# A change to a kernel

A Trainium2 kernel in raw Bass. Each change is traced through the code before it is run; then its result is given, and at the end why.

## The inputs

From the reference program:

~~~python
kernel_name = 'mk_flamingo_gated_d1_seqx_r8_4f330a'
~~~

The reference program's inputs, by name, type and shape:

~~~text
x: float32 [4, 256, 256]
ctx_1024: float32 [4, 64, 128]
mask_BxS2_bf1: bool [4, 64]
g_xattn: float32 [1]
g_ffn: float32 [1]
L0_xattn_Wq: float32 [256, 2048]
L0_xattn_Wk: float32 [128, 1024]
L0_xattn_Wv: float32 [128, 1024]
L0_xattn_Wo: float32 [2048, 256]
L0_ffn_gate_w: float32 [4, 256]
L0_ffn_w1: float32 [4, 512, 256]
L0_ffn_w3: float32 [4, 512, 256]
L0_ffn_w2: float32 [4, 256, 512]
L0_ffn_sw1: float32 [256, 256]
L0_ffn_sw3: float32 [256, 256]
L0_ffn_sw2: float32 [256, 256]
~~~

## The kernel

This version passes the check below. Parts that the changes do not touch are left out, as marked.

~~~python
import math
from contextlib import ExitStack
import concourse.bass as bass
from concourse import mybir
F32 = mybir.dt.float32
F32R = mybir.dt.float32r
BF16 = mybir.dt.bfloat16
I32 = mybir.dt.int32
U32 = mybir.dt.uint32
U8 = mybir.dt.uint8
ALU = mybir.AluOpType
ACT = mybir.ActivationFunctionType
AX = mybir.AxisListType
P = 128
NB, T, D = 4, 256, 256
S, DV = 64, 128
NH, NG, HD = 16, 8, 128
KD = D // P
NT = NB * T // P
TPB = T // P
NE, H, HS = 4, 512, 256
JE, JS = H // P, HS // P
NM = JS + NE * JE
SW = NH * S
# ... lines 25 to 31 stand in the diff
RS = 4
SCALE = float(HD) ** -0.5
EPS = 1e-5
MASKED = 1e30
HALVES = [(0, 4), (4, 8)]
GROUPS = [(0, 4), (4, 8)]
FIRST = (2 * 4 * P - NE * (P - 1) + P - 1) // P
# ... lines 39 to 41 left out
    eng.wait_ge(sem, n)
def build(nc, x, ctxT_kv0, mask, gates, kvq, wo, gwT, ffn, ident_c, before_c, out):
    with ExitStack() as ctx:
        def sb(name, shape, dt=F32):
# ... lines 46 to 55 stand in the diff
        PT_hi = sb("PT_hi", [P, NG, P], F32R)
        PT_lo = sb("PT_lo", [P, NG, P], F32R)
        w_hi = sb("w_hi", [P, JS, FFC], F32R)
        w_lo = sb("w_lo", [P, JS, FFC], F32R)
        raw = sb("raw", [P, RS, FFC])
        probs = sb("probs", [P, TPB, SW])
        xn0 = sb("xn0", [P, TPB, D])
        xn2 = sb("xn2", [P, 2, D])
        ident = sb("ident", [P, P])
        before = sb("before", [P, NE * NE])
        mask_u8 = sb("mask_u8", [P, NB * S], U8)
        bias = sb("bias", [P, NB * S], F32R)
        onerow = sb("onerow", [P, P], F32R)
        anyvalid = sb("anyvalid", [P, NB])
        tga = sb("tga", [P, NB])
        gates_sb = sb("gates_sb", [P, 2])
        tg = sb("tg", [P, 2])
        gw_sb = sb("gw_sb", [P, KD * NE])
        gw = sb("gw", [P, KD, 2 * NE], F32R)
# ... lines 75 to 85 left out
        mhalf = sb("mhalf", [P, NT])
        euler = sb("euler", [P, NT * NE])
        mx = sb("mx", [P, TPB, NH])
        den = sb("den", [P, TPB, NH])
        rcp = sb("rcp", [P, TPB, NH])
        logits = sb("logits", [P, NT, NE])
        lmax = sb("lmax", [P, NT])
        lsub = sb("lsub", [P, NT, NE])
        lexp = sb("lexp", [P, NT, NE])
# ... lines 95 to 107 left out
        hit = sb("hit", [P, NT * NE, NJ], BF16)
        val = sb("val", [P, NT * NE, 5], BF16)
        iota_j = sb("iota_j", [P, P])
        iota_i = sb("iota_i", [P, NBLK])
# ... lines 112 to 123 left out
        warm = sb("warm", [P, 1])
        past = sb("past", [P, NBLK, NE])
        pskip = sb("pskip", [P, NBLK, NE])
        csum = sb("csum", [P, NBLK])
        col = sb("col", [P, NBLK], I32)
        exp_of = sb("exp_of", [P, NBLK], I32)
        tok_tab = sb("tok_tab", [P, NCOL], U32)
# ... lines 131 to 156 stand in the diff
        raw_wo = probs[:, 0, :].rearrange("p (s n) -> p s n", s=2)
        VT = probs[:, 1, 0:2 * NB * S].rearrange("p (s n) -> p s n", s=2)
        ctx_kv0 = probs[:, 1, 2 * NB * S:2 * NB * S + NB * S + 2 * HD]
        ctx_sb = ctx_kv0[:, 0:NB * S]
# ... lines 161 to 164 left out
        x2d = nc.dram_tensor("x2d", (NT * P, D), F32, kind="Internal").ap()
# ... lines 166 to 169 left out
        sh_ps, sd_ps = bankQ[:, 0, 0:HS], bankQ[:, 1, 0:D]
        turn_ps = bankS[:, 0, :]
        y_acc = bankS[:, 1, 0:D]
        pv_acc = [{NT - 3: bankP[:, 0, 0:D], NT - 2: bankP[:, 1, 0:D]}.get(n, y_acc) for n in range(NT)]
# ... lines 174 to 176 left out
        tab_ps = bankR[:, 1, 128:128 + NE * 5 * NJ].rearrange("p (e v j) -> p e v j", e=NE, v=5)
# ... lines 178 to 193 left out
        sc_ps, mx_ok, sub_ok, exp_ok = sem("sc_ps"), sem("mx_ok"), sem("sub_ok"), sem("exp_ok")
        den_ok, rcp_ok, p_ok = sem("den_ok"), sem("rcp_ok"), sem("p_ok")
        pt_ps, pt_hi, pt_lo = sem("pt_ps"), sem("pt_hi"), sem("pt_lo")
        pv_ps, x1_ok, st2, mv2_ok = sem("pv_ps"), sem("x1_ok"), sem("st2"), sem("mv2_ok")
# ... lines 198 to 202 left out
        lsub_ok, lexp_ok, keep_ok, place_done = sem("lsub_ok"), sem("lexp_ok"), sem("keep_ok"), sem("place_done")
        lists, route, spot_ok, sel_ok, comb_ok, wpart = sem("lists"), sem("route"), sem("spot_ok"), sem("sel_ok"), sem("comb_ok"), sem("wpart")
# ... lines 205 to 217 left out
        def by_head(ap):
            return ap.rearrange("p (h s) -> p h s", s=S)
        def xtile(n):
            return x_sb[:, bass.ds(n * D, D)]
# ... lines 222 to 225 left out
        def _(sp):
# ... lines 227 to 233 left out
            def load_ffn(m):
                if m >= RS:
                    sp.wait_ge(wf_lo, m - RS + 1)
                s = (m + 2) % RS
                sp.dma_start(raw[:, s, :], ffn[m]).then_inc(ffn_ld[s], 16)
            def store_x2(n):
                sp.wait_ge(xn2_ok, n + 1)
                sp.dma_start(x2d[cols(n), :], xn2[:, n % 2, :]).then_inc(x2_st[n % 2], 16)
# ... lines 242 to 252 left out
            sp.dma_start(x_sb[:, :].rearrange("p (t d) -> p t d", d=D), x.rearrange("(t p) d -> p t d", p=P)).then_inc(x_ld, 16)
# ... lines 254 to 260 left out
            load_ffn(0)
            load_ffn(1)
            sp.wait_ge(wq_lo, NG)
# ... lines 264 to 274 stand in the diff
                sp.dma_start(out[cols(n), :], xtile(n)).then_inc(base_st, 16)
            sp.wait_ge(base_st, 16 * NT)
            sp.wait_ge(y_add, 16 * NBLK)
        @block.tensor
        def _(pe):
            def keys_values(g, s, n):
                if isinstance(g, int) and g == 0:
                    pe.wait_ge(ctx_ld, 16)
                    w = ctx_kv0[:, NB * S:]
# ... lines 284 to 287 left out
                pe.matmul(bankP[:, s, 0:NB * S], w[:, 0:HD], ctx_sb[:, :], start=True, stop=True)
                pe.matmul(bankP[:, s, NB * S:], w[:, HD:], ctx_sb[:, :], start=True, stop=True).then_inc(kv_ps, 1)
            def query_side(g, s):
                pe.wait_ge(kv_sb, g + 1)
                pe.wait_ge(wq_lo, g + 1)
                for hh in range(2):
                    wait(pe, a_lo, (g - 1) * 2 + hh + 1)
                    for k in range(KD):
                        c = hh * D + k * P
                        mm = split3(pe, bankQ[:, hh, k * D:(k + 1) * D], w_hi[:, s, c:c + P], w_lo[:, s, c:c + P],
                                    KT_hi[:, s, :], KT_lo[:, s, :], True, True)
                    mm.then_inc(a_ps, 1)
            def output_side(g, s, n):
                pe.wait_ge(wo_ld[s], (n + 1) * 16)
                for pair in range(2):
                    wait(pe, vo_lo, (g - 1) * 2 + pair + 1)
                    for r in range(2):
                        b = pair * 2 + r
                        for hh in range(2):
                            mm = pe.matmul(bankR[hh * S:(hh + 1) * S, pair, r * D:(r + 1) * D], VT[:, s, b * S:(b + 1) * S],
                                           raw_wo[:, s, hh * D:(hh + 1) * D], start=True, stop=True)
# ... lines 309 to 317 left out
            def turn_x(b):
                pe.wait_ge(xn_ok, (b + 1) * TPB)
                wait(pe, xt_lo, b)
                for par in range(TPB):
                    for k in range(KD):
                        c = (par * KD + k) * P
                        mm = pe.transpose(turn_ps[:, c:c + P], xn0[:, par, k * P:(k + 1) * P], ident[:, :])
                mm.then_inc(xt_ps, 1)
            def scores_half(n, hf):
                b = n // TPB
                acc = scores_ps[n % 2][:, hf, :]
                pe.matmul(acc, onerow[:, :], bias[:, b * S:(b + 1) * S].unsqueeze(1).to_broadcast([P, NH // 2, S]),
                          start=True, stop=False)
                for k in range(KD):
                    mm = split3(pe, acc, xT_hi[:, k, cols(n)], xT_lo[:, k, cols(n)],
                                A_hi[:, k, b, hf * 512:(hf + 1) * 512], A_lo[:, k, b, hf * 512:(hf + 1) * 512],
                                False, k == KD - 1)
                return mm
            def scores(n):
                pe.wait_ge(xt_lo, n // TPB + 1)
                wait(pe, sub_ok, n - 1)
                scores_half(n, 0)
                scores_half(n, 1).then_inc(sc_ps, 1)
# ... lines 341 to 347 left out
            def attend(n, q):
# ... lines 349 to 353 left out
                for g in range(q * NG // 2, (q + 1) * NG // 2):
                    mm = split3(pe, pv_acc[n], PT_hi[:, g, :], PT_lo[:, g, :], VO_hi[:, n // TPB, g, :], VO_lo[:, n // TPB, g, :],
                                g == 0, g == NG - 1)
                if q == 1:
                    mm.then_inc(pv_ps, 1)
# ... lines 359 to 461 left out
            def turn_hidden(i):
                pe.wait_ge(h_gate, i + 1)
                wait(pe, h_lo, i)
                for j in range(JE):
                    mm = pe.transpose(hid_ps[:, j * P:(j + 1) * P], hid_f[:, i % 2, j * P:(j + 1) * P], ident[:, :])
                mm.then_inc(h_ps, 1)
            def down_block(i, e):
                pe.wait_ge(h_lo, i + 1)
                wait(pe, y_ok, i)
                hi = e_hi[:, bass.ds(e, 1), :].rearrange("p a (j c) -> p (a j) c", c=FFC)
                lo = e_lo[:, bass.ds(e, 1), :].rearrange("p a (j c) -> p (a j) c", c=FFC)
                for j in range(JE):
                    o = slice(j * P, (j + 1) * P)
                    mm = split3(pe, y_acc, hT_hi[:, i % 2, o], hT_lo[:, i % 2, o], hi[:, j, UPC:FFC], lo[:, j, UPC:FFC],
                                j == 0, j == JE - 1)
                mm.then_inc(y_ps, 1)
# ... lines 478 to 495 left out
            scores_half(0, 1).then_inc(sc_ps, 1)
# ... lines 497 to 561 left out
            for i in range(NBLK):
                if i + 1 < NBLK:
                    turn_block(i + 1)
# ... lines 565 to 582 stand in the diff
            def split_wq(g, s, n):
                act.wait_ge(kvq_ld[s], (n + 1) * 16)
                wait(act, a_ps, (g - 1) * 2)
                act.copy(w_hi[:, s, 0:2 * D], raw_kvq[:, s, 2 * HD:KVQ]).then_inc(wq_hi, 1)
            def split_k(g, s):
                act.wait_ge(kv_ps, g + 1)
                act.copy(KT_hi[:, s, :], bankP[:, s, 0:NB * S]).then_inc(k_hi, 1)
            def evict_query_side(g):
                for hh in range(2):
                    act.wait_ge(a_ps, g * 2 + hh + 1)
                    act.copy(A_hi[:, :, :, bass.ds(g * 2 * S + hh * S, S)],
                             bankQ[:, hh, :].rearrange("p (k b s) -> p k b s", k=KD, b=NB)).then_inc(a_hi, 1)
            def evict_output_side(g):
                for pair in range(2):
                    act.wait_ge(vo_ps, g * 2 + pair + 1)
                    act.copy(VO_hi[:, pair * 2:pair * 2 + 2, bass.ds(g, 1), :].rearrange("p b a n -> p b (a n)"),
# ... lines 599 to 609 left out
            def normal_x(b):
                wait(act, xt_ps, b)
                for n in range(b * TPB, (b + 1) * TPB):
                    act.activation(xn0[:, n % TPB, :], xtile(n), ACT.Identity, bias=mrneg[:, n:n + 1],
                                   scale=rstd[:, n:n + 1]).then_inc(xn_ok, 1)
            def split_x(b):
                act.wait_ge(xt_ps, b + 1)
                act.copy(xT_hi[:, :, b * TPB * P:(b + 1) * TPB * P].rearrange("p k (t n) -> p t k n", n=P),
                         turn_ps.rearrange("p (t k n) -> p t k n", t=TPB, k=KD)).then_inc(xt_hi, 1)
            def exponent(n):
                act.wait_ge(sub_ok, n + 1)
                act.activation(probs[:, n % 2, :], probs[:, n % 2, :], ACT.Exp, scale=SCALE).then_inc(exp_ok, 1)
# ... lines 622 to 631 left out
            def split_x2(n):
                act.wait_ge(x2_ps, n + 1)
                act.copy(xT_hi[:, :, cols(n)], turn_ps[:, 0:D].rearrange("p (k n) -> p k n", k=KD)).then_inc(x2_hi, 1)
            def split_w(m):
                s = (m + 2) % RS
                act.wait_ge(ffn_ld[s], (m // RS + 1) * 16)
                if m < JS:
                    act.wait_ge(a_ps, 2 * NG)
# ... lines 640 to 646 stand in the diff
                act.wait_ge(s_up, n + 1)
                wait(act, s_ps, n - 1)
                act.activation(s_hid[:, n % 2, :], su_ps[n % 2][:, 0:HS], ACT.Silu).then_inc(s_silu, 1)
            def shared_split(n):
                act.wait_ge(s_ps, n + 1)
                wait(act, s_dn, n - 1)
                act.copy(sT_hi[:, n % 2, :], sh_ps).then_inc(s_hi, 1)
            def shared_out(n):
                act.wait_ge(s_dn, n + 1)
                wait(act, xf_ok, n - 1)
                act.activation(s_y[:, n % 2, :], sd_ps, ACT.Copy, scale=tg[:, 1:2]).then_inc(s_out, 1)
            def split_block(i):
                act.wait_ge(g_ps, i + 1)
                wait(act, u_ps, 2 * (i - 1))
                act.copy(gT_hi[:, i % 2, :], turn_ps[:, 0:D]).then_inc(g_hi, 1)
            def silu_block(i):
                act.wait_ge(u_ps, 2 * i + 1)
                wait(act, h_ps, i - 1)
                act.activation(hid_f[:, i % 2, :], up_ps[i % 2][:, 0, :], ACT.Silu).then_inc(h_silu, 1)
            def split_hidden(i):
                act.wait_ge(h_ps, i + 1)
                wait(act, y_ps, i - 1)
                act.copy(hT_hi[:, i % 2, :], hid_ps).then_inc(h_hi, 1)
            def column_of(i):
                if i in (0, FIRST):
                    act.wait_ge(list_ok, 1 if i == 0 else 2)
                return act.value_load(col[0:1, i:i + 1], min_val=0, max_val=(NE * NJ if i < FIRST else NCOL) - 1)
            def out_block(i, c):
                act.wait_ge(y_ps, i + 1)
                if i in (0, FIRST):
                    act.wait_ge(wgt_ok, 1 if i == 0 else 2)
                wait(act, y_add, 16 * (i - 3))
                act.activation(y_blk[:, i % 4, :], y_acc, ACT.Copy,
                               scale=(wgt_first if i < FIRST else wgt_tab)[:, bass.ds(c, 1)]).then_inc(y_ok, 1)
# ... lines 681 to 685 left out
            act.copy(gw[:, :, 0:NE], gw_sb[:, :].rearrange("p (k e) -> p k e", k=KD)).then_inc(gwhi_ok, 1)
# ... lines 687 to 698 left out
            split_w(0)
            for hf, ready, done in ((0, sub_half, exp_half), (1, sub_ok, exp_ok)):
                act.wait_ge(ready, 1)
                act.activation(first_tile[:, hf, :], first_tile[:, hf, :], ACT.Exp, scale=SCALE).then_inc(done, 1)
                if hf == 0:
                    split_x(1)
            split_w(1)
# ... lines 706 to 709 left out
            split_p(0, 1)
            split_x(2)
            exponent(2)
# ... lines 713 to 758 stand in the diff
            shared_out(NT - 2)
            shared_out(NT - 1)
            c = [column_of(0)]
            for i in range(NBLK):
# ... lines 763 to 776 stand in the diff
            def split_kv(g, s):
                dve.wait_ge(k_hi, g + 1)
                dve.tensor_tensor(KT_lo[:, s, :], bankP[:, s, 0:NB * S], KT_hi[:, s, :].bitcast(F32), ALU.subtract)
                wait(dve, vo_ps, (g - 1) * 2)
                dve.tensor_copy(VT[:, s, :], bankP[:, s, NB * S:]).then_inc(kv_sb, 1)
            def evict_query_side(g):
                for hh in range(2):
                    dve.wait_ge(a_hi, g * 2 + hh + 1)
                    o = bass.ds(g * 2 * S + hh * S, S)
                    dve.tensor_tensor(A_lo[:, :, :, o], bankQ[:, hh, :].rearrange("p (k b s) -> p k b s", k=KD, b=NB),
                                      A_hi[:, :, :, o].bitcast(F32), ALU.subtract).then_inc(a_lo, 1)
            def evict_output_side(g):
                for pair in range(2):
                    dve.wait_ge(vo_hi, g * 2 + pair + 1)
                    dve.tensor_tensor(VO_lo[:, pair * 2:pair * 2 + 2, bass.ds(g, 1), :].rearrange("p b a n -> p b (a n)"),
                                      bankR[:, pair, :].rearrange("p (b n) -> p b n", b=2),
                                      VO_hi[:, pair * 2:pair * 2 + 2, bass.ds(g, 1), :].rearrange("p b a n -> p b (a n)").bitcast(F32),
# ... lines 794 to 803 left out
            def mask_row():
# ... lines 805 to 808 left out
                dve.tensor_reduce(anyvalid[:, :], mask_f[:, :].rearrange("p (b s) -> p b s", s=S), AX.X, ALU.max).then_inc(prep, 1)
            def split_x(b):
                dve.wait_ge(xt_hi, b + 1)
                for par in range(TPB):
                    o = cols(b * TPB + par)
                    ins = dve.tensor_tensor(xT_lo[:, :, o], turn_ps[:, par * D:(par + 1) * D].rearrange("p (k n) -> p k n", k=KD),
                                            xT_hi[:, :, o].bitcast(F32), ALU.subtract)
                ins.then_inc(xt_lo, 1)
            def by_head_ps(n):
                return scores_ps[n % 2][:, :, :].rearrange("p a (h s) -> p (a h) s", s=S)
            def maximum(n):
                dve.wait_ge(sc_ps, n + 1)
                dve.tensor_reduce(mx[:, n % 2, :], by_head_ps(n), AX.X, ALU.max).then_inc(mx_ok, 1)
            def less_max(n):
                dve.wait_ge(mx_ok, n + 1)
                wait(dve, pt_ps, 2 * (n - 1))
                dve.tensor_tensor(by_head(probs[:, n % 2, :]), by_head_ps(n), mx[:, n % 2, :].unsqueeze(2).to_broadcast([P, NH, S]),
# ... lines 826 to 847 left out
            def add_attention(n):
                dve.wait_ge(pv_ps, n + 1)
                b = n // TPB
# ... lines 851 to 857 left out
            def split_x2(n):
                dve.wait_ge(x2_hi, n + 1)
                dve.tensor_tensor(xT_lo[:, :, cols(n)], turn_ps[:, 0:D].rearrange("p (k n) -> p k n", k=KD),
                                  xT_hi[:, :, cols(n)].bitcast(F32), ALU.subtract).then_inc(x2_lo, 1)
# ... lines 862 to 864 left out
            def shared_gate(n):
                dve.wait_ge(s_silu, n + 1)
                dve.tensor_tensor(s_hid[:, n % 2, :], su_ps[n % 2][:, HS:2 * HS], s_hid[:, n % 2, :], ALU.mult).then_inc(s_gate, 1)
            def shared_split(n):
                dve.wait_ge(s_hi, n + 1)
                dve.tensor_tensor(sT_lo[:, n % 2, :], sh_ps, sT_hi[:, n % 2, :].bitcast(F32), ALU.subtract).then_inc(s_lo, 1)
            def choose(h):
                t0, t1 = GROUPS[h]
                k, nt = h * 10, t1 - t0
                lg = logits[:, t0:t1, :]
                def pairs(ap):
                    return ap[:, t0:t1, :].rearrange("p t (e j) -> p t e j", e=NE)
                dve.wait_ge(lg_rd, t1)
                dve.wait_ge(made_ok, 2)
                dve.tensor_reduce(lmax[:, t0:t1], lg, AX.X, ALU.max).then_inc(route, 1)
                dve.tensor_tensor(pairs(gt), lg.unsqueeze(2).to_broadcast([P, nt, NE, NE]),
                                  lg.unsqueeze(3).to_broadcast([P, nt, NE, NE]), ALU.is_gt).then_inc(route, 1)
                dve.tensor_tensor(pairs(eq), lg.unsqueeze(2).to_broadcast([P, nt, NE, NE]),
                                  lg.unsqueeze(3).to_broadcast([P, nt, NE, NE]), ALU.is_equal).then_inc(route, 1)
                dve.wait_ge(route, k + 1)
                dve.tensor_tensor(lsub[:, t0:t1, :], lg, lmax[:, t0:t1].unsqueeze(2).to_broadcast([P, nt, NE]),
                                  ALU.subtract).then_inc(lsub_ok, 1)
                dve.wait_ge(route, k + 3)
                dve.tensor_tensor(eq[:, t0:t1, :], eq[:, t0:t1, :], before[:, :].unsqueeze(1).to_broadcast([P, nt, NE * NE]),
                                  ALU.mult).then_inc(route, 1)
                dve.wait_ge(route, k + 4)
                dve.tensor_tensor(gt[:, t0:t1, :], gt[:, t0:t1, :], eq[:, t0:t1, :], ALU.add).then_inc(route, 1)
                dve.wait_ge(route, k + 5)
                dve.tensor_reduce(rank[:, t0:t1, :], pairs(gt), AX.X, ALU.add).then_inc(route, 1)
                dve.wait_ge(route, k + 6)
                dve.tensor_scalar(keep16[:, t0:t1, :], rank[:, t0:t1, :], 2.0, None, ALU.is_lt).then_inc(keep_ok, 1)
                dve.tensor_scalar(rest[:, t0:t1, :], rank[:, t0:t1, :], 2.0, None, ALU.is_ge).then_inc(wpart, 1)
                dve.tensor_scalar(keep[:, t0:t1, :], rank[:, t0:t1, :], 2.0, tg[:, 1:2], ALU.is_lt, ALU.mult).then_inc(wpart, 1)
                dve.wait_ge(wpart, h * 8 + 1)
                dve.tensor_tensor(rest[:, t0:t1, :], rest[:, t0:t1, :], from_end[:, t0:t1].unsqueeze(2).to_broadcast([P, nt, NE]),
                                  ALU.mult).then_inc(wpart, 1)
            def settle(h):
                t0, t1 = GROUPS[h]
                a, z = t0 * NE, t1 * NE
                k = h * 10 + 6
                dve.wait_ge(place_done, h + 1)
                dve.wait_ge(wpart, h * 8 + 3)
                dve.tensor_tensor(place[:, a:z].rearrange("p (t e) -> p t e", e=NE), place_ps[h][:, t0:t1, :], rest[:, t0:t1, :],
                                  ALU.add).then_inc(route, 1)
                dve.tensor_scalar(count_i[:, :], count_ps[h], float(h * (P - 1)), None, ALU.add).then_inc(settled, 1)
                dve.wait_ge(route, k + 1)
                dve.tensor_scalar(slot[:, a:z], place[:, a:z], P - 1, None, ALU.bitwise_and).then_inc(route, 1)
                dve.tensor_scalar(blk[:, a:z], place[:, a:z], 7, None, ALU.logical_shift_right).then_inc(route, 1)
            def spots(h, t0, t1):
                a, z = t0 * NE, t1 * NE
                dve.wait_ge(route, h * 10 + 9)
                dve.tensor_tensor(spot[:, a:z, :], iota_j[:, :].unsqueeze(1).to_broadcast([P, z - a, P]),
                                  slot[:, a:z].unsqueeze(2).to_broadcast([P, z - a, P]), ALU.is_equal).then_inc(spot_ok, 1)
            def select(h):
                a, z = GROUPS[h][0] * NE, GROUPS[h][1] * NE
                n = z - a
                dve.tensor_tensor(hit[:, a:z, :], iota_j[:, 0:NJ].unsqueeze(1).to_broadcast([P, n, NJ]),
                                  blk[:, a:z].unsqueeze(2).to_broadcast([P, n, NJ]), ALU.is_equal).then_inc(route, 1)
                dve.wait_ge(route, h * 10 + 10)
                dve.wait_ge(spot_ok, 2 * h + 2)
                dve.tensor_tensor(sel[:, a:z, :, :], hit[:, a:z, :].unsqueeze(2).to_broadcast([P, n, 2, NJ]),
                                  val[:, a:z, 0:2].unsqueeze(3).to_broadcast([P, n, 2, NJ]), ALU.mult).then_inc(sel_ok, 1)
            def weigh(h):
                t0, t1 = GROUPS[h]
                a, z = t0 * NE, t1 * NE
                n, k = z - a, h * 8 + 3
                dve.wait_ge(lexp_ok, h + 1)
                dve.tensor_reduce(lsum[:, t0:t1], lexp[:, t0:t1, :], AX.X, ALU.add).then_inc(wpart, 1)
                dve.wait_ge(wpart, k + 1)
                dve.reciprocal(lrcp[:, t0:t1], lsum[:, t0:t1]).then_inc(wpart, 1)
                dve.wait_ge(wpart, k + 2)
                dve.tensor_tensor(lexp[:, t0:t1, :], lexp[:, t0:t1, :], lrcp[:, t0:t1].unsqueeze(2).to_broadcast([P, t1 - t0, NE]),
                                  ALU.mult).then_inc(wpart, 1)
                dve.wait_ge(wpart, k + 3)
                dve.tensor_tensor(comb[:, a:z].rearrange("p (t e) -> p t e", e=NE), lexp[:, t0:t1, :], keep[:, t0:t1, :],
                                  ALU.mult).then_inc(wpart, 1)
                dve.wait_ge(wpart, k + 4)
                dve.tensor_copy(val[:, a:z, 2], comb[:, a:z]).then_inc(wpart, 1)
                dve.wait_ge(wpart, k + 5)
                dve.tensor_tensor(cres[:, a:z], comb[:, a:z], val[:, a:z, 2], ALU.subtract).then_inc(comb_ok, 1)
                dve.wait_ge(comb_ok, h * 3 + 1)
                dve.tensor_copy(val[:, a:z, 3], cres[:, a:z]).then_inc(comb_ok, 1)
                dve.wait_ge(comb_ok, h * 3 + 2)
                dve.tensor_tensor(val[:, a:z, 4], cres[:, a:z], val[:, a:z, 3], ALU.subtract).then_inc(comb_ok, 1)
                dve.wait_ge(comb_ok, h * 3 + 3)
                dve.tensor_tensor(selw[:, a:z, :, :], hit[:, a:z, :].unsqueeze(2).to_broadcast([P, n, 3, NJ]),
                                  val[:, a:z, 2:5].unsqueeze(3).to_broadcast([P, n, 3, NJ]), ALU.mult).then_inc(selw_ok, 1)
            def list_first():
# ... lines 953 to 957 left out
                dve.tensor_scalar(full_end[:, 1:], blk_end[:, 1:], float(FIRST), None, ALU.min).then_inc(lists, 1)
                dve.wait_ge(lists, 3)
                dve.tensor_tensor(taken[:, 0:NE], full_end[:, 1:], full_end[:, 0:NE], ALU.subtract).then_inc(lists, 1)
                dve.tensor_tensor(past[:, 0:FIRST, :], iota_i[:, 0:FIRST].unsqueeze(2).to_broadcast([P, FIRST, NE]),
                                  full_end[:, 1:].unsqueeze(1).to_broadcast([P, FIRST, NE]), ALU.is_ge).then_inc(lists, 1)
                dve.wait_ge(lists, 4)
                dve.tensor_scalar(skip[:, :], taken[:, 0:NE], -1.0, float(NJ), ALU.mult, ALU.add).then_inc(lists, 1)
                dve.tensor_tensor(ahead[:, :], taken[:, 1:], taken[:, 0:NE], ALU.subtract).then_inc(lists, 1)
                list_end(0, FIRST, 0.0, 7)
            def list_rest():
                dve.wait_ge(settled, 2)
                dve.tensor_scalar(nblk[:, :], count_i[:, :], 7, None, ALU.logical_shift_right).then_inc(lists, 1)
                dve.wait_ge(lists, 11)
                dve.tensor_tensor(left[:, :], nblk[:, :], taken[:, 0:NE], ALU.subtract).then_inc(lists, 1)
                dve.wait_ge(lists, 12)
                dve.tensor_tensor_scan(blk_end[:, 1:], ones4[:, :], left[:, :], 0.0, ALU.mult, ALU.add).then_inc(lists, 1)
                dve.scalar_tensor_tensor(skip[:, :], ahead[:, :], float(NJ), left[:, :], ALU.add, ALU.subtract).then_inc(lists, 1)
                dve.wait_ge(lists, 13)
                n = NBLK - FIRST
                dve.tensor_tensor(past[:, FIRST:, :], iota_i[:, 0:n].unsqueeze(2).to_broadcast([P, n, NE]),
                                  blk_end[:, 1:].unsqueeze(1).to_broadcast([P, n, NE]), ALU.is_ge).then_inc(lists, 1)
                list_end(FIRST, NBLK, taken[:, 0:1], 15)
# ... lines 980 to 990 left out
            def read_tokens(h):
                dve.wait_ge(tok_ps, h + 1)
                with nc.allow_low_precision("small whole numbers"):
                    dve.tensor_reduce(tok_tab[:, 0:NE * NJ].rearrange("p (e j) -> p e j", e=NE),
                                      tab_ps[:, :, 0:2, :].rearrange("p e v j -> p e j v"), AX.X, ALU.add).then_inc(tokt_ok, 1)
                dve.wait_ge(tokt_ok, h + 1)
            def read_weights(h):
                dve.wait_ge(wgt_ps, h + 1)
                dve.tensor_reduce((wgt_first, wgt_tab)[h][:, 0:NE * NJ].rearrange("p (e j) -> p e j", e=NE),
                                  tab_ps[:, :, 2:5, :].rearrange("p e v j -> p e j v"), AX.X, ALU.add).then_inc(wgt_ok, 1)
            def tokens_of(i):
                c = dve.value_load(col[0:1, i:i + 1], min_val=0, max_val=NCOL - 1)
                dve.tensor_copy(tok[:, i:i + 1], tok_tab[:, bass.ds(c, 1)]).then_inc(tok_ok, 1)
            def split_block(i):
                dve.wait_ge(g_hi, i + 1)
                dve.tensor_tensor(gT_lo[:, i % 2, :], turn_ps[:, 0:D], gT_hi[:, i % 2, :].bitcast(F32), ALU.subtract).then_inc(g_lo, 1)
            def gate_block(i):
                dve.wait_ge(h_silu, i + 1)
                dve.wait_ge(u_ps, 2 * i + 2)
                dve.tensor_tensor(hid_f[:, i % 2, :], up_ps[i % 2][:, 1, :], hid_f[:, i % 2, :], ALU.mult).then_inc(h_gate, 1)
            def split_hidden(i):
                dve.wait_ge(h_hi, i + 1)
                dve.tensor_tensor(hT_lo[:, i % 2, :], hid_ps, hT_hi[:, i % 2, :].bitcast(F32), ALU.subtract).then_inc(h_lo, 1)
# ... lines 1014 to 1019 left out
            dve.memset(wgt_tab[:, NE * NJ:], 0.0)
# ... lines 1021 to 1041 left out
            for hf, ready, mx_done, sub_done in ((0, sc_half, mx_half, sub_half), (1, sc_ps, mx_ok, sub_ok)):
# ... lines 1043 to 1046 left out
                dve.tensor_tensor(by_head(first_tile[:, hf, :]), by_head_ps(0)[:, h, :],
                                  mx[:, 0, h].unsqueeze(2).to_broadcast([P, NH // 2, S]), ALU.subtract).then_inc(sub_done, 1)
# ... lines 1049 to 1059 left out
            dve.tensor_tensor(gw[:, :, NE:], gw_sb[:, :].rearrange("p (k e) -> p k e", k=KD), gw[:, :, 0:NE].bitcast(F32), ALU.subtract).then_inc(gwlo_ok, 1)
# ... lines 1061 to 1082 left out
            for n in range(2, 6):
# ... lines 1084 to 1086 left out
                split_x2(n - 2)
# ... lines 1088 to 1096 left out
            split_x2(4)
# ... lines 1098 to 1102 left out
            choose(0)
            split_p(7, 1)
            split_x2(5)
            add_attention(6)
            statistics(6)
# ... lines 1108 to 1128 stand in the diff
            read_tokens(0)
            tokens_of(0)
            tokens_of(1)
            shared_gate(4)
            shared_split(3)
            tokens_of(2)
            tokens_of(3)
# ... lines 1136 to 1172 stand in the diff
            def split_wq(g, s):
                pool.wait_ge(wq_hi, g + 1)
                pool.tensor_tensor(w_lo[:, s, 0:2 * D], raw_kvq[:, s, 2 * HD:KVQ], w_hi[:, s, 0:2 * D].bitcast(F32),
                                   ALU.subtract).then_inc(wq_lo, 1)
            def finish_x(h):
                t0, t1 = HALVES[h]
                pool.wait_ge(vare_ok, h + 1)
                pool.tensor_tensor(rstd[:, t0:t1], vare[:, t0:t1], mhalf[:, t0:t1], ALU.pow).then_inc(rstd_ok, 1)
                pool.wait_ge(rstd_ok, h + 1)
                pool.tensor_tensor(mrneg[:, t0:t1], mneg[:, t0:t1], rstd[:, t0:t1], ALU.mult).then_inc(mrneg_ok, 1)
            def normal_p(n):
                pool.wait_ge(rcp_ok, n + 1)
                pool.tensor_tensor(by_head(probs[:, n % 2, :]), by_head(probs[:, n % 2, :]),
                                   rcp[:, n % 2, :].unsqueeze(2).to_broadcast([P, NH, S]), ALU.mult).then_inc(p_ok, 1)
            def scale_x2(n):
# ... lines 1188 to 1190 left out
                pool.tensor_tensor(rstd2[:, n:n + 1], vare2[:, n:n + 1], mhalf[:, n:n + 1], ALU.pow).then_inc(rstd2_ok, 1)
                pool.wait_ge(rstd2_ok, n + 1)
                pool.tensor_scalar(mrneg2[:, n:n + 1], mv2[:, n * 2:n * 2 + 1], -1.0, rstd2[:, n:n + 1], ALU.mult, ALU.mult).then_inc(mrneg2_ok, 1)
            def split_w(m):
                pool.wait_ge(wf_hi, m + 1)
                if m < JS:
# ... lines 1197 to 1203 stand in the diff
                t0, t1 = GROUPS[h]
                pool.wait_ge(lsub_ok, h + 1)
                pool.tensor_tensor(lexp[:, t0:t1, :], euler[:, t0 * NE:t1 * NE].rearrange("p (t e) -> p t e", e=NE),
                                   lsub[:, t0:t1, :], ALU.pow).then_inc(lexp_ok, 1)
            def add_shared(n):
                pool.wait_ge(s_out, n + 1)
                pool.tensor_tensor(xtile(n), xtile(n), s_y[:, n % 2, :], ALU.add).then_inc(xf_ok, 1)
            def gather(i):
                if i == 0:
                    for s in range(2):
                        pool.wait_ge(x2_st[s], 64)
                pool.wait_ge(tok_ok, i + 1)
                wait(pool, g_ps, i - 3)
                pool.indirect_dma_start(out=x_blk[:, i % 4, :], out_offset=None, in_=x2d[:, :],
                                        in_offset=bass.IndirectOffsetOnAxis(ap=tok[:, i:i + 1], axis=0),
                                        bounds_check=NT * P - 1).then_inc(gx_ld[i % 4], 16)
# ... lines 1220 to 1229 left out
            pool.iota(iota_i[:, :], [[1, NBLK]], base=0, channel_multiplier=0, allow_small_or_imprecise_dtypes=True)
# ... lines 1231 to 1233 left out
            pool.iota(tok_tab[:, NE * NJ:], [[0, NE - 1]], base=0, channel_multiplier=1)
# ... lines 1235 to 1244 left out
                    split_wq(it * 2 + s, s)
            finish_x(1)
            split_w(0)
# ... lines 1248 to 1287 stand in the diff
    import concourse.bacc as bacc
    from concourse import mybir as _mybir
    from concourse.bass_utils import run_bass_kernel_spmd
    a = np.asarray
    kv = [a(w).reshape(DV, NG, HD).transpose(1, 0, 2) for w in (L0_xattn_Wk, L0_xattn_Wv)]
    ctxT = a(ctx_1024).transpose(2, 0, 1).reshape(DV, NB * S)
    wqT = a(L0_xattn_Wq).reshape(D, NG, 2, HD).transpose(1, 3, 2, 0).reshape(NG, HD, 2 * D)
    wo = a(L0_xattn_Wo).reshape(NG, 2, HD, D).transpose(0, 2, 1, 3).reshape(NG, HD, 2 * D)
    def hidden_tiles(w1, w3, w2):
        n = w1.shape[0] // P
        ups = [w.reshape(n, P, KD, P).transpose(0, 3, 2, 1).reshape(n, P, KD * P) for w in (w1, w3)]
        return np.concatenate(ups + [w2.T.reshape(n, P, D)], axis=2)
# ... lines 1300 to 1302 left out
    arrays = {
        "x": a(x).reshape(NB * T, D),
        "ctxT_kv0": np.concatenate([ctxT, kv[0][0], kv[1][0]], axis=1),
        "mask": np.broadcast_to(a(mask_BxS2_bf1).view(np.uint8).reshape(1, NB * S), (P, NB * S)),
# ... lines 1307 to 1309 left out
        "gwT": a(L0_ffn_gate_w).reshape(NE, KD, P).transpose(2, 1, 0).reshape(P, KD * NE),
# ... lines 1311 to 1316 left out
    for name, v in arrays.items():
        v = np.ascontiguousarray(v)
        feed[f"{name}_dram"] = v
        args.append(nc.dram_tensor(f"{name}_dram", v.shape, _mybir.dt.from_np(v.dtype), kind="ExternalInput").ap())
    out = nc.dram_tensor("out_dram", (NB * T, D), F32, kind="ExternalOutput").ap()
    build(nc, *args, out)
    r = run_bass_kernel_spmd(nc, [feed], core_ids=[0])
    return r.results[0]["out_dram"].reshape(NB, T, D)
~~~

## The check

Each version is built for the chip and then run in the instruction-level simulator with its race detector on. The run must end, and the outputs must be finite and agree with the reference within bounds. A version can fail by a data race, a semaphore race, a deadlock, NaN or inf, wrong values, a read of memory that it has not written, or a refusal by the build. The simulator fills memory that was never written with NaN and refuses most reads of bytes that still belong to an earlier tile.

## Change 1, to the kernel above

~~~diff
--- before.py
+++ after.py
@@ -25,7 +25,7 @@
 KVQ = 2 * HD + 2 * D
 UPC = 2 * KD * P
 FFC = UPC + D
-REG = 4 * SW * KD
+REG = 2 * SW * KD
 NBLK = 2 * NT + NE - 1
 NJ = NT
 NCOL = NE * NJ + NE - 1
@@ -46,10 +46,10 @@
             return ctx.enter_context(nc.sbuf_tensor(name, shape, dt))
         def sem(name):
             return ctx.enter_context(nc.semaphore(name))
-        reg = sb("reg", [P, NB, REG], F32R)
-        reg_at = nc.sbuf_base - NB * REG * 4
-        def over(name, b, at, shape, dt):
-            return nc.alloc_sbuf_tensor_at(name, shape, dt, offset=reg_at + (b * REG + at) * 4)
+        reg = sb("reg", [P, 2 * NB * REG], F32R)
+        reg_at = nc.sbuf_base - 2 * NB * REG * 4
+        def over(name, at, shape, dt):
+            return nc.alloc_sbuf_tensor_at(name, shape, dt, offset=reg_at + at * 4)
         x_sb = sb("x_sb", [P, NT * D])
         xT_hi = sb("xT_hi", [P, KD, NT * P], F32R)
         xT_lo = sb("xT_lo", [P, KD, NT * P], F32R)
@@ -131,26 +131,28 @@
         wgt_tab = sb("wgt_tab", [P, NCOL])
         wgt_first = sb("wgt_first", [P, NE * NJ])
         tok = sb("tok", [P, NBLK], U32)
-        A_hi = reg[:, :, 0:2 * SW].rearrange("p b (k n) -> p k b n", k=KD)
-        A_lo = reg[:, :, 2 * SW:4 * SW].rearrange("p b (k n) -> p k b n", k=KD)
-        VO_hi = reg[:, :, 4 * SW:6 * SW].rearrange("p b (g n) -> p b g n", g=NG)
-        VO_lo = reg[:, :, 6 * SW:8 * SW].rearrange("p b (g n) -> p b g n", g=NG)
+        A_all = reg[:, 0:NB * REG].rearrange("p (b n) -> p b n", b=NB)
+        VO_all = reg[:, NB * REG:].rearrange("p (b n) -> p b n", b=NB)
+        A_hi = A_all[:, :, 0:2 * SW].rearrange("p b (k n) -> p k b n", k=KD)
+        A_lo = A_all[:, :, 2 * SW:].rearrange("p b (k n) -> p k b n", k=KD)
+        VO_hi = VO_all[:, :, 0:2 * SW].rearrange("p b (g n) -> p b g n", g=NG)
+        VO_lo = VO_all[:, :, 2 * SW:].rearrange("p b (g n) -> p b g n", g=NG)
         WE = JE * FFC
-        e_hi = reg[:, :, 0:WE]
-        e_lo = reg[:, :, WE:2 * WE]
-        SP = 2 * WE
-        spot = over("spot", 0, SP, [P, NT * NE, P], BF16)
-        s_hid = over("s_hid", 1, SP, [P, 2, HS], F32)
-        s_y = over("s_y", 1, SP + 512, [P, 2, D], F32)
-        sT_hi = over("sT_hi", 1, SP + 1024, [P, 2, HS], F32R)
-        sT_lo = over("sT_lo", 1, SP + 1536, [P, 2, HS], F32R)
-        hT = over("hT", 2, SP, [P, 2, 2, H], F32R)
+        e_all = reg[:, 0:NE * 2 * WE].rearrange("p (e n) -> p e n", e=NE)
+        e_hi, e_lo = e_all[:, :, 0:WE], e_all[:, :, WE:]
+        SP2, SP3 = (NB + 2) * REG, (NB + 3) * REG
+        spot = over("spot", SP2, [P, NT * NE, P], BF16)
+        s_hid = over("s_hid", SP2 + 2048, [P, 2, HS], F32)
+        s_y = over("s_y", SP2 + 2560, [P, 2, D], F32)
+        sT_hi = over("sT_hi", SP2 + 3072, [P, 2, HS], F32R)
+        sT_lo = over("sT_lo", SP2 + 3584, [P, 2, HS], F32R)
+        hT = over("hT", SP3, [P, 2, 2, H], F32R)
         hT_hi, hT_lo = hT[:, :, 0, :], hT[:, :, 1, :]
-        sel = over("sel", 2, SP + 1024, [P, NT * NE, 2, NJ], BF16)
+        sel = over("sel", SP3 + 1024, [P, NT * NE, 2, NJ], BF16)
         selw = sb("selw", [P, NT * NE, 3, NJ], BF16)
-        gT_hi = over("gT_hi", 3, SP, [P, 2, KD * P], F32R)
-        gT_lo = over("gT_lo", 3, SP + 512, [P, 2, KD * P], F32R)
-        hid_f = over("hid_f", 3, SP + 1024, [P, 2, H], F32)
+        gT_hi = over("gT_hi", SP3 + 2048, [P, 2, KD * P], F32R)
+        gT_lo = over("gT_lo", SP3 + 2560, [P, 2, KD * P], F32R)
+        hid_f = over("hid_f", SP3 + 3072, [P, 2, H], F32)
         x_blk = probs[:, 0, :].rearrange("p (s n) -> p s n", s=4)
         y_blk = probs[:, 1, :].rearrange("p (s n) -> p s n", s=4)
         raw_kvq = raw
@@ -264,11 +266,14 @@
             sp.wait_ge(kv_ps, NG)
             for m in range(2, 6):
                 load_ffn(m)
+            load_ffn(6)
+            load_ffn(7)
             store_x2(0)
-            for n in range(1, 7):
-                load_ffn(2 * n + 4)
+            for n in range(1, 6):
+                load_ffn(2 * n + 6)
                 store_x2(n)
-                load_ffn(2 * n + 5)
+                load_ffn(2 * n + 7)
+            store_x2(6)
             store_x2(7)
             for n in range(NT):
                 sp.wait_ge(xf_ok, n + 1)
@@ -565,18 +570,21 @@
                 up_block(i, e[i])
                 if i + 1 < NBLK:
                     e.append(expert_of(i + 1))
-                if i > 0:
+                if 0 < i < NBLK - 1:
                     turn_hidden(i - 1)
-                if i > 1:
+                if 1 < i < NBLK - 1:
                     down_block(i - 2, e[i - 2])
-                if i == 0:
+                if i == 1:
                     weight_table(0)
-                if i == 1:
+                if i == 2:
                     token_table(1)
-                if i == 4:
+                if i == 5:
                     weight_table(1)
+                if i == NBLK - 2:
+                    down_block(NBLK - 3, e[NBLK - 3])
+                    turn_hidden(NBLK - 2)
+            down_block(NBLK - 2, e[NBLK - 2])
             turn_hidden(NBLK - 1)
-            down_block(NBLK - 2, e[NBLK - 2])
             down_block(NBLK - 1, e[NBLK - 1])
         @block.scalar
         def _(act):
@@ -640,7 +648,9 @@
                     to = w_hi[:, m, :]
                 else:
                     e, j = divmod(m - JS, JE)
-                    act.wait_ge(sc_ps, (e + 1) * TPB)
+                    act.wait_ge(*((sc_ps, 2 * TPB + e * TPB) if e < NE - 1 else (pv_ps, 2 * TPB)))
+                    if e == NE - 2:
+                        act.wait_ge(pv_ps, TPB)
                     to = e_hi[:, e, j * FFC:(j + 1) * FFC]
                 act.copy(to, raw[:, s, :]).then_inc(wf_hi, 1)
             def shared_silu(n):
@@ -713,46 +723,49 @@
             normal_x(3)
             split_w(2)
             split_p(1, 0)
+            split_w(3)
             split_p(1, 1)
             split_x(3)
             exponent(3)
-            split_w(3)
+            split_w(4)
             normal_x2(0)
+            split_w(5)
             split_p(2, 0)
             for n in range(2, 6):
                 split_p(n, 1)
                 split_x2(n - 2)
                 exponent(n + 2)
-                split_w(2 * n)
+                split_w(2 * n + 2)
                 normal_x2(n - 1)
-                split_w(2 * n + 1)
+                split_w(2 * n + 3)
                 split_p(n + 1, 0)
             split_p(6, 1)
             split_x2(4)
-            act.activation(warm[:, :], mhalf[:, 0:1], ACT.Silu)
-            split_w(12)
+            split_w(14)
             normal_x2(5)
+            split_w(15)
             split_p(7, 0)
             split_p(7, 1)
             split_x2(5)
-            split_w(13)
+            split_w(16)
             normal_x2(6)
+            act.wait_ge(lsub_ok, 1)
+            t1 = GROUPS[0][1]
+            act.activation(lexp[:, 0:t1, :], lsub[:, 0:t1, :], ACT.Exp).then_inc(lexp_ok, 1)
+            act.activation(warm[:, :], mhalf[:, 0:1], ACT.Silu)
             split_x2(6)
             shared_silu(0)
             normal_x2(7)
             shared_silu(1)
-            split_w(14)
+            split_w(17)
             shared_split(0)
             split_x2(7)
             shared_silu(2)
             shared_split(1)
-            split_w(15)
             for n in range(3, NT):
                 shared_silu(n)
                 shared_out(n - 3)
                 shared_split(n - 1)
-                if n < 5:
-                    split_w(13 + n)
             shared_out(NT - 3)
             split_block(0)
             shared_split(NT - 1)
@@ -763,14 +776,17 @@
                 if i + 1 < NBLK:
                     split_block(i + 1)
                 silu_block(i)
-                if i > 0:
+                if 0 < i < NBLK - 1:
                     split_hidden(i - 1)
-                if i > 1:
+                if 1 < i < NBLK - 1:
                     out_block(i - 2, c[i - 2])
                 if i + 1 < NBLK:
                     c.append(column_of(i + 1))
+                if i == NBLK - 2:
+                    out_block(NBLK - 3, c[NBLK - 3])
+                    split_hidden(NBLK - 2)
+            out_block(NBLK - 2, c[NBLK - 2])
             split_hidden(NBLK - 1)
-            out_block(NBLK - 2, c[NBLK - 2])
             out_block(NBLK - 1, c[NBLK - 1])
         @block.vector
         def _(dve):
@@ -1108,21 +1124,21 @@
             aggregate(6)
             read_logits(5)
             settle(0)
+            spots(0, 0, 2)
+            split_x2(6)
             add_attention(7)
             statistics(7)
             aggregate(7)
-            split_x2(6)
             shared_gate(0)
             read_logits(6)
-            spots(0, 0, 2)
+            spots(0, 2, 4)
             shared_gate(1)
             shared_split(0)
             split_x2(7)
-            spots(0, 2, 4)
+            select(0)
             shared_gate(2)
             shared_split(1)
             read_logits(7)
-            select(0)
             list_first()
             shared_gate(3)
             shared_split(2)
@@ -1136,37 +1152,40 @@
             shared_gate(5)
             shared_split(4)
             tokens_of(4)
-            weigh(0)
+            choose(1)
             shared_gate(6)
             shared_split(5)
-            choose(1)
+            settle(1)
             shared_gate(7)
             shared_split(6)
+            spots(1, 4, 6)
             split_block(0)
             shared_split(7)
-            settle(1)
             for i in range(NBLK):
                 if i + 1 < NBLK:
                     split_block(i + 1)
                 gate_block(i)
                 if i == 0:
-                    spots(1, 4, 6)
+                    weigh(0)
                     spots(1, 6, 8)
+                if 0 < i < NBLK - 1:
+                    split_hidden(i - 1)
+                if i == NBLK - 2:
+                    split_hidden(NBLK - 2)
+                if i == 1:
                     select(1)
+                    list_rest()
+                if i == 2:
                     read_weights(0)
-                if i > 0:
-                    split_hidden(i - 1)
-                if i == 1:
-                    list_rest()
                     read_tokens(1)
                     tokens_of(FIRST)
                     tokens_of(FIRST + 1)
-                if i == 2:
+                if i == 3:
                     weigh(1)
-                if i == 4:
+                if i == 5:
                     read_weights(1)
-                if i > 1 and i + FIRST < NBLK:
-                    tokens_of(i + FIRST)
+                if i > 2 and i + FIRST - 1 < NBLK:
+                    tokens_of(i + FIRST - 1)
             split_hidden(NBLK - 1)
         @block.gpsimd
         def _(pool):
@@ -1197,7 +1216,6 @@
                     lo, hi = w_lo[:, m, :], w_hi[:, m, :]
                 else:
                     e, j = divmod(m - JS, JE)
-                    pool.wait_ge(pv_ps, (e + 1) * TPB)
                     lo, hi = (w[:, e, j * FFC:(j + 1) * FFC] for w in (e_lo, e_hi))
                 pool.tensor_tensor(lo, raw[:, (m + 2) % RS, :], hi.bitcast(F32), ALU.subtract).then_inc(wf_lo, 1)
             def raise_e(h):
@@ -1248,40 +1266,40 @@
             normal_p(0)
             split_w(1)
             normal_p(1)
+            split_w(2)
             normal_p(2)
+            split_w(3)
             scale_x2(0)
+            split_w(4)
             normal_p(3)
+            split_w(5)
             for n in range(2, 6):
-                split_w(2 * n - 2)
+                split_w(2 * n + 2)
                 scale_x2(n - 1)
-                split_w(2 * n - 1)
+                split_w(2 * n + 3)
                 normal_p(n + 2)
-            split_w(10)
+            split_w(14)
             scale_x2(5)
-            split_w(11)
+            split_w(15)
             scale_x2(6)
-            split_w(12)
+            split_w(16)
             scale_x2(7)
-            raise_e(0)
-            split_w(13)
-            split_w(14)
-            split_w(15)
+            split_w(17)
             add_shared(0)
             add_shared(1)
-            gather(0)
-            gather(1)
-            split_w(16)
-            gather(2)
-            gather(3)
-            split_w(17)
-            for n in range(2, NT):
+            add_shared(2)
+            for i in range(4):
+                gather(i)
+            for n in range(3, NT):
                 add_shared(n)
             gather(4)
             raise_e(1)
             for i in range(NBLK):
                 scatter(i)
-                if i + FIRST < NBLK:
-                    gather(i + FIRST)
+                if i == 0:
+                    gather(FIRST)
+                if i + FIRST + 1 < NBLK:
+                    gather(i + FIRST + 1)
 def kernel(x, ctx_1024, mask_BxS2_bf1, g_xattn, g_ffn, L0_xattn_Wq, L0_xattn_Wk, L0_xattn_Wv, L0_xattn_Wo,
            L0_ffn_gate_w, L0_ffn_w1, L0_ffn_w3, L0_ffn_w2, L0_ffn_sw1, L0_ffn_sw3, L0_ffn_sw2):
     import numpy as np
~~~

### Trace

1. Hunks in order.
- REG halves; `reg` becomes flat `[P, 2*NB*REG]`; `over` takes an absolute float offset.
- A_*, VO_*, e_*, spot, s_*, sT_*, hT, sel, gT_*, hid_f get new offsets.
- SP: ffn loads run two further ahead of the x2 stores.
- PE: weight_table(0), token_table(1), weight_table(1) each move one block later; the tail is reordered.
- Act: new waits in split_w (sc_ps, pv_ps); split_w is called earlier; an Exp into lexp is added (lexp_ok); the tail is reordered.
- DVE: spots, select, settle, choose, weigh, list_rest, read_* and tokens_of move.
- Pool: the pv_ps wait is dropped, split_w moves earlier, raise_e(0) is removed, gathers move.

2. Layout in floats. SW = 1024, REG = 2*1024*2 = 4096, total 2*4*4096 = 32768, the same 128 KiB as 4*8192. A for batch b is at 4096b and VO for batch b at 16384+4096b. WE = 4*768 = 3072, so expert e is at 6144e and the experts end at 24576 = SP2. SP2 holds spot (4096 bf16 = 2048 floats) and then four 512-float buffers, ending exactly at 28672 = SP3. SP3 holds hT 0..2048, gT_hi 2048, gT_lo 2560, hid_f 3072..4096. Everything ends at 32768. However, sel is at SP3+1024, inside hT; it is followed in step 6.

3. Do the expert weights overwrite live A or VO? Expert 0 (0..6144) covers A of b0 and half of b1; `(sc_ps, 2 * TPB + e * TPB)` gives 4, so tiles 0..3 are scored. Expert 1 (to 12288) needs b2; the wait is 6. Expert 2 (to 18432) needs A b3 and VO b0; the waits are sc_ps 8 and pv_ps 2. Expert 3 (to 24576) needs VO b0 and b1; the wait is pv_ps 4. Pool's dropped pv_ps wait is covered by `pool.wait_ge(wf_hi, m + 1)`, which follows Act's copy. The regions close.

Do spot and the s_* buffers hit live VO b2? spots(0,0,2) comes after add_attention(6), which waits pv_ps 7, past tiles 4 and 5. shared_silu(0) follows Act's split_x2(6), which depends on the same add. sel lies in VO b3; select(0) follows add_attention(7), pv_ps 8. These close too.

4. Can the ring or the earlier waits lock? load_ffn(7) waits wf_lo 4, so it needs Pool split_w(3), which is before scale_x2(0); Act's split_w(3) also precedes normal_x2(0). Act's split_w(2) waits sc_ps 4 after exponent(2), so it needs scores(3) before split_p(1,0). The printed waits in scores(3) are xt_lo 2 and sub_ok 2, already met by split_x(1) and less_max(1); its place in the PE stream is left out, so nothing is shown to lock here.

The ring counts agree: Act, Pool and SP all take m = 0..17 in order.

5. lexp_ok now has two incrementing engines, Act for half 0 and Pool for half 1. Could Pool's increment meet weigh(0)'s wait for 1? raise_e(1) waits lsub_ok 2, from choose(1), which waits lg_rd 8. Those logits need split_x2(7), which Act issues after the Exp on its strict FIFO queue. The DVE chain through x2_hi 8 therefore follows the Exp, and the increments have one order. The Exp reads lsub after lsub_ok 1. Operands are SBUF fp32, legal on Act.

6. sel and hT. hT is `[P, 2, 2, H]` with H = 512, so slot 1's high half is SP3+1024..1536. sel is 32*2*8 bf16 = 1024 bytes = 256 floats, SP3+1024..1280. So sel lies wholly under `hT_hi[:, 1, 0:256]`; half 1 of sel (entries 16..31) is under columns 128..256. The overlap existed before the change; does the new schedule still keep the two apart?

The writer of hT slot 1 is Act's split_hidden(1): `act.wait_ge(h_ps, i + 1)` gives h_ps 2, and `wait(act, y_ps, i - 1)` gives y_ps 0, no constraint.

PE by hand. Trip i=1: turn_block(2), up_block(1), turn_hidden(0), weight_table(0). Trip i=2: turn_block(3), up_block(2), turn_hidden(1) (h_ps becomes 2), down_block(0), then `if i == 2: token_table(1)`. Before the change token_table(1) closed trip 1, ahead of turn_hidden(1), so h_ps 2 implied its matmuls were complete. Now h_ps 2 fires before down_block(0) and token_table(1) are even issued.

Act by hand, trip i=2: split_block(3) needs g_ps 4; silu_block(2) needs u_ps 5 and h_ps 1; split_hidden(1) needs h_ps 2. All come from PE instructions ahead of token_table(1). Act therefore copies hid_ps into hT_hi slot 1 with no edge from token_table(1).

7. Does token_table(1) read sel? Its body is left out. But sel is produced by select, counted by sel_ok, holds the two token planes `val[:, a:z, 0:2]`, and `tab_ps[:, :, 0:2, :]` is what read_tokens reads after tok_ps; the weight planes use selw, a separate tensor. sel has no other evident consumer.

8. A second test, resting on printed lines alone: DVE's write of sel in select(1) against Act's write. DVE trip i=1: split_block(2), gate_block(1) (h_gate 2), split_hidden(0) (h_lo 1), then select(1). PE turn_hidden(1) waits `h_gate, i + 1` = 2 and h_lo 1, both met before select(1) runs. split_block(2) (g_lo 3) is also earlier in DVE's stream. So Act's split_hidden(1) has no printed wait behind select(1) either. The write of sel is unordered with the copy into the same bytes. In the old code select(1) stood in trip 0, before gate_block(1).

Program distance does not rescue it: the Trainium skill's overview says that engines run in parallel and synchronise only through semaphores. Reversing the argument, token_table(1) waiting for sel_ok orders it after select(1) but holds back nothing on Act.

9. Remaining places, briefly. read_weights(0) in trip 2 follows split_hidden(1) on DVE, and Act issues split_hidden(1) before out_block(0), so wgt_ok 1 is reachable. list_rest in trip 1 precedes column_of(5) in Act trip 4; FIRST = 643 // 128 = 5. gather(5) follows scatter(0), whose y_ok 1 comes in Act trip 2, before turn_block(5) in PE trip 4. read_weights(1) in trip 5 precedes out_block(5) in trip 7. In the tail, down_block(NBLK-3) now precedes turn_hidden(NBLK-2), and Act's and DVE's orders match it. No lock appears.

10. Weighing. The layout and weight waits hold. The fault is moving select(1) and token_table(1) one trip later while sel still shares bytes with hT slot 1: Act's split_hidden(1) and select(1)'s write of sel have no ordering. If the copy lands first, token indices would also go bad, but the unordered access itself is expected to be reported first. A lock from the unseen place of scores(3) remains only possible. The forecast is a data race.

Verdict before the run: it fails with a data race (chance of passing: 8 in 100).

### Result

The version deadlocked.

~~~text
DeadlockException: Deadlock detected!
simulate(): machine quiescent with 11 timeline(s) still parked — deadlock:
  Core 0: DVE waits for an instruction of its own.
  The program has branches, so an instruction said to be still to come may never run.
  Core 0: DVE is stuck at I-5451 (TensorTensor, kernel.py:915): wpart (Sem179) is 5 and must be >= 9. DVE I-5451 (TensorTensor, kernel.py:915) would add 1, but DVE is stuck at it; 10 more instructions would add to it.
  Core 0: PL is stuck at I-6039 (TensorTensor, kernel.py:1228): s_out (Sem195) is 5 and must be >= 6. ACT I-4335 (Activation, kernel.py:667) would add 1, but comes 3 instructions after I-4331, where ACT is stuck; 2 more instructions would add to it.
  Core 0: PE is stuck at I-1083 (EventSemaphore, just before kernel.py:396): s_gate (Sem190) is 6 and must be >= 7. DVE I-5453 (TensorTensor, kernel.py:883) would add 1, but comes 1 instruction after I-5451, where DVE is stuck; 1 more instruction would add to it.
  Core 0: ACT is stuck at I-4331 (EventSemaphore, just before kernel.py:663): s_ps (Sem
~~~

## Trying a fix

DVE stops inside `choose(1)`: `wpart` is 5 and must be at least 9. Each `choose` adds three and each `weigh` five, so `h * 8` assumes choose, weigh, choose, weigh. The change put `weigh(0)` after `choose(1)`: 3 plus `rest` and `keep` gives 5, and the missing increments stand behind the wait on DVE itself. PL, PE and ACT wait downstream; ACT's line is cut. Every `wpart` base must follow the new order: `h * 3` in `choose` and `settle`, `6 + h * 5` in `weigh`. This keeps the later `weigh(0)`. Trace steps 6 to 8 also hold: delaying `select(1)` and `token_table(1)` exposes `sel` to `split_hidden(1)`. `sel` needs other bytes; `PT_hi` is finished with once `add_attention(7)` has seen `pv_ps` 8, before `select(0)`.

~~~diff
--- before.py
+++ after.py
@@ -55,4 +55,5 @@
         xT_lo = sb("xT_lo", [P, KD, NT * P], F32R)
         PT_hi = sb("PT_hi", [P, NG, P], F32R)
+        PT_at = (nc.sbuf_base - reg_at) // 4 - NG * P
         PT_lo = sb("PT_lo", [P, NG, P], F32R)
         w_hi = sb("w_hi", [P, JS, FFC], F32R)
@@ -149,5 +150,5 @@
         hT = over("hT", SP3, [P, 2, 2, H], F32R)
         hT_hi, hT_lo = hT[:, :, 0, :], hT[:, :, 1, :]
-        sel = over("sel", SP3 + 1024, [P, NT * NE, 2, NJ], BF16)
+        sel = over("sel", PT_at, [P, NT * NE, 2, NJ], BF16)
         selw = sb("selw", [P, NT * NE, 3, NJ], BF16)
         gT_hi = over("gT_hi", SP3 + 2048, [P, 2, KD * P], F32R)
@@ -912,5 +913,5 @@
                 dve.tensor_scalar(rest[:, t0:t1, :], rank[:, t0:t1, :], 2.0, None, ALU.is_ge).then_inc(wpart, 1)
                 dve.tensor_scalar(keep[:, t0:t1, :], rank[:, t0:t1, :], 2.0, tg[:, 1:2], ALU.is_lt, ALU.mult).then_inc(wpart, 1)
-                dve.wait_ge(wpart, h * 8 + 1)
+                dve.wait_ge(wpart, h * 3 + 1)
                 dve.tensor_tensor(rest[:, t0:t1, :], rest[:, t0:t1, :], from_end[:, t0:t1].unsqueeze(2).to_broadcast([P, nt, NE]),
                                   ALU.mult).then_inc(wpart, 1)
@@ -920,5 +921,5 @@
                 k = h * 10 + 6
                 dve.wait_ge(place_done, h + 1)
-                dve.wait_ge(wpart, h * 8 + 3)
+                dve.wait_ge(wpart, h * 3 + 3)
                 dve.tensor_tensor(place[:, a:z].rearrange("p (t e) -> p t e", e=NE), place_ps[h][:, t0:t1, :], rest[:, t0:t1, :],
                                   ALU.add).then_inc(route, 1)
@@ -944,5 +945,5 @@
                 t0, t1 = GROUPS[h]
                 a, z = t0 * NE, t1 * NE
-                n, k = z - a, h * 8 + 3
+                n, k = z - a, 6 + h * 5
                 dve.wait_ge(lexp_ok, h + 1)
                 dve.tensor_reduce(lsum[:, t0:t1], lexp[:, t0:t1, :], AX.X, ALU.add).then_inc(wpart, 1)
~~~

The waits in `choose(1)` become 4, in `settle(1)` 6, in `weigh(0)` 7 to 11 and in `weigh(1)` 12 to 16, each reached by earlier DVE instructions. `sel` takes 256 of the 1024 floats of `PT_hi`, adds no space and leaves `hT` alone. Two risks rest on left-out lines: a later use of `PT_hi`, and a PE order in which `place_done` 2 needs `shared_gate(7)`, which now follows `settle(1)`. A pass is more likely than not. Chance of passing: 71 in 100.

The patched version passed the check.

The run bears out the `wpart` recount; the patched version was not run on a chip. The patch cures the fault and keeps the later `weigh(0)`, giving up nothing printed. That `sel` had to move is not proven by a run of its own: no run of the new order reached `select(1)` with `sel` under `hT`. That `PT_hi` stays free is a guess at left-out lines; the passing run speaks for it, without testing it alone.

## Why change 1 failed

The deciding rule is the code's own arithmetic: a wait cannot be met by increments queued behind it on the same in-order queue. Before the change, `weigh(0)` stood ahead of `choose(1)` and supplied them. The opposite slip is as real: with the new order and the old base in `weigh`, its first wait would already be met, and the reciprocal would lose its guard.

A chip would hang too; the Trainium skill on debugging hangs names unsatisfiable semaphore waits as a cause.

The trace in hindsight. Step 9 failed: it ends "No lock appears" after checking the gathers, tables and tail, yet no step counted `wpart`. Step 1 had listed that settle, choose and weigh move, and step 5 followed `choose(1)` only for `lsub_ok`. The trace in effect took it that moving whole functions within one in-order queue keeps their waits valid. The same count shows that settle(1) would have asked for 11 with 6 available.

The race of steps 6 to 8 was not run: DVE stops in choose(1), before select(1). The overlap of `sel` with slot 1 of `hT_hi` follows from the printed offsets, and the printed lines show no ordering, so it is a likely second fault. The patched version does not have it, since `sel` now lies over `PT_hi`. Step 10 ranked this race first, although the deadlock is certain and earlier.

To carry over. When a change reorders functions that share one counting semaphore, recount the increments queued before every wait whose constant encodes the old order, such as `h * 8 + 1`. Look both for waits that can never be met and for waits that are met too early.
